# A change to a kernel

A Trainium2 kernel in raw Bass. Each change is traced through the code before it is run; then its result is given, and at the end why.

## The inputs

The reference program's inputs, by name, type and shape:

~~~text
x: float32 [3125, 128]
src: int32 [103125]
dst: int32 [103125]
L0_gnn_Wl1: float32 [128, 128]
L0_gnn_bl1: float32 [128]
L0_gnn_Wr1: float32 [128, 128]
L0_gnn_Wl2: float32 [128, 128]
L0_gnn_bl2: float32 [128]
L0_gnn_Wr2: float32 [128, 128]
L1_gnn_W_self: float32 [128, 128]
L1_gnn_b_self: float32 [128]
L1_gnn_W_neigh: float32 [128, 128]
L1_gnn_b_neigh: float32 [128]
L2_gnn_W_neigh1: float32 [128, 128]
L2_gnn_W_self1: float32 [128, 128]
L2_gnn_b_self1: float32 [128]
L2_gnn_W_neigh2: float32 [128, 128]
L2_gnn_W_self2: float32 [128, 128]
L2_gnn_b_self2: float32 [128]
L2_gnn_W_neigh3: float32 [128, 128]
L2_gnn_W_self3: float32 [128, 128]
L2_gnn_b_self3: float32 [128]
L3_gnn_Wq: float32 [128, 128]
L3_gnn_bq: float32 [128]
L3_gnn_Wk: float32 [128, 128]
L3_gnn_bk: float32 [128]
L3_gnn_Wv: float32 [128, 128]
L3_gnn_bv: float32 [128]
L3_gnn_Wo: float32 [128, 128]
L3_gnn_bo: float32 [128]
L3_gnn_gamma1: float32 [128]
L3_gnn_beta1: float32 [128]
L3_gnn_gamma2: float32 [128]
L3_gnn_beta2: float32 [128]
~~~

## The kernel

This version passes the check below. Parts that the changes do not touch are left out, as marked.

~~~python
from contextlib import ExitStack
import concourse.bass as bass
from concourse import mybir
F32 = mybir.dt.float32
BF16 = mybir.dt.bfloat16
I32 = mybir.dt.int32
ALU = mybir.AluOpType
ACT = mybir.ActivationFunctionType
AX = mybir.AxisListType
ENG = mybir.EngineType
P = 128
N = 3125
E = 103125
D = 128
H = 8
DH = D // H
NT = -(-N // P)
NP = NT * P
NA = 3136
# ... lines 20 to 23 left out
GB = 4
# ... lines 25 to 32 left out
TW = D + H
# ... lines 34 to 37 left out
AHEAD = 4
EARLY = 20
PAD_DST = 4096
PARTS = 3
YW = PARTS * D
PASSES = 7
X_IN = (0, 2, 3, 6)
X_OUT = (2, 3, 6)
S_IN = (1, 2, 3, 4, 5, 6)
# ... lines 47 to 56 stand in the diff
class Num:
    def __init__(self, c, k=None, m=2):
        self.c, self.k, self.m = c, k, m
# ... lines 60 to 63 left out
    def value(self, scale=1):
        return self.c * scale if self.k is None else self.k * (self.m * scale) + self.c * scale
    def slot(self, n=2):
        return self.c % n
    def count(self, engine, sem, held=None):
        if self.c > 0:
            engine.wait_ge(sem, self.value())
            if held is not None:
                engine.sem_inc(held, 1)
    def landed(self, engine, sems, held=None):
        if self.c >= 0:
            n = len(sems)
            turn = (self.c // n + 1) * 16
            engine.wait_ge(sems[self.slot(n)], turn if self.k is None else self.k * (self.m // n * 16) + turn)
            if held is not None:
                engine.sem_inc(held, 1)
class Chain:
    def __init__(self, engine, sem):
        self.engine, self.sem, self.steps, self.turned = engine, sem, 0, 0
    def start(self, ins):
        ins.then_inc(self.sem, 1)
        self.steps += 1
        return self.steps
    def wait(self, number):
        self.engine.wait_ge(self.sem, self.turned + number)
    def settle(self):
        self.engine.wait_ge(self.sem, self.turned + self.steps)
    def step(self, ins):
        self.start(ins)
        self.settle()
# ... lines 94 to 103 left out
        before = chain.steps
# ... lines 105 to 113 left out
        before = chain.steps
# ... lines 115 to 121 left out
def exists(dt, lag):
    assert lag < PEELED
    return dt.k is not None or 0 <= dt.c - lag < NT
def stage(do, dt, lag):
    if exists(dt, lag):
        do(dt - lag)
# ... lines 128 to 132 left out
def program(nc, t):
    with ExitStack() as ctx:
# ... lines 135 to 154 left out
        counts = ctx.enter_context(nc.sbuf_tensor("counts", [P, NT * NA + D], BF16))
# ... lines 156 to 164 left out
class Room:
    def __init__(self, whole, start=0):
        self.whole, self.at = whole, start
    def take(self, name, shape, dt=F32):
# ... lines 169 to 172 left out
        piece = self.whole[0:shape[0], self.at:self.at + units]
        self.at += units + -units % 16
        assert self.at <= NT * NA + D, name
        piece = piece if dt == BF16 else piece.bitcast(dt)
        names = "abcd"[:len(shape) - 1]
        return piece.rearrange(f"p ({' '.join(names)}) -> p {' '.join(names)}", **dict(zip(names[1:], shape[2:])))
def phase(nc, stack, tag="", clear=False):
    handles = []
    def sb(name, shape, dt=F32):
        return stack.enter_context(nc.sbuf_tensor(name + tag, shape, dt))
    def ps(name, n):
        return [stack.enter_context(nc.psum_tensor(f"{name}{i}{tag}", [P, 512], F32)) for i in range(n)]
    def sem(name):
        if not clear:
            return stack.enter_context(nc.semaphore(name + tag))
# ... lines 188 to 195 left out
def build_counts(nc, t, v, counts):
    SB = 2 * GB
    KW = NT * WP
    MID = KW // 2
    with ExitStack() as ctx:
# ... lines 201 to 217 left out
        left = [src_tile[:, 0:SB * P // 2].bitcast(BF16).rearrange("p (s n) -> p s n", s=SB), sb("left", [P, SB, P], BF16)]
# ... lines 219 to 222 left out
                 .rearrange("p (g h n c) -> p g h n c", g=2, h=2, c=4))
        square = key_low[:, :].bitcast(BF16)[:, 0:2 * SB * P].rearrange("p (g s n) -> p g s n", g=2, s=SB)
        STREAM = TB * UB
# ... lines 226 to 234 stand in the diff
        row_base = sb("row_base", [P, CR], I32)
        col_base = sb("col_base", [P, NC], I32)
        row_rel = src_low[:, NC // 2:NC].bitcast(BF16).rearrange("p (g e) -> p g e", g=CR)
# ... lines 238 to 243 left out
        cols = counts[:, 0:NT * NA].rearrange("p (t n) -> p t n", n=NA)
        rows_in, cols_in, starts_out, starts_in = sem("rows_in"), sem("cols_in"), sem("starts_out"), sem("starts_in")
        consts, start_ready, keys_ready = sem("consts"), sem("start_ready"), sem("keys_ready")
        right_ready, mm_done, column_sums = sem("right_ready"), sem("mm_done"), sem("column_sums")
# ... lines 248 to 251 left out
        zero_ready, first_zeroed, act_zeroed, zero_copied = (
            sem(n) for n in ("zero_ready", "first_zeroed", "act_zeroed", "zero_copied"))
        first_in = sem("first_in")
        ident_ready, flat_tested, all_tested, flag_read = (sem(n) for n in ("ident_ready", "flat_tested", "all_tested", "flag_read"))
        held = sem("held")
        block = ctx.enter_context(nc.Block())
        @block.sync
        def _(sp):
# ... lines 260 to 266 left out
            sp.dma_start(base_row[:, :], t["group_first"].rearrange("(a n) -> a n", a=1)).then_inc(bases_in, 16)
            sp.wait_ge(start_ready, 1)
            sp.dma_start(v.base.rearrange("(p g) -> p g", g=CR), start_i[:, :]).then_inc(starts_out, 16)
# ... lines 270 to 276 stand in the diff
            sp.dma_start(v.first_index[:, :], t["src_cols"][:, 0:(GS - 1) * GC]).then_inc(first_in, 16)
            sp.wait_ge(rel_out, 32)
            sp.wait_ge(first_in, 16)
        @block.gpsimd
        def _(pool):
            chain = Chain(pool, pool_steps)
            nc.gpsimd.memset(zero[:, :], 0.0).then_inc(zero_ready, 1)
            chain.step(nc.gpsimd.iota(iota_i[:, :], [[1, KW]], base=-MID, channel_multiplier=0))
# ... lines 285 to 291 stand in the diff
                nc.gpsimd.affine_select(out=v.ident[:, :], in_=v.ident[:, :], compare_op=ALU.not_equal, fill=1.0,
                                        base=0, pattern=[[-1, P]], channel_multiplier=1).then_inc(ident_ready, 1)
            def make_lanes():
# ... lines 295 to 311 left out
            def differences(g):
# ... lines 313 to 315 left out
                nc.gpsimd.tensor_tensor(square[:, g.slot(), :, :].rearrange("p (h c) n -> p h c n", h=2)[:, :, 0:BY_POOL, :],
                                        place.unsqueeze(1).unsqueeze(1).to_broadcast([P, 2, BY_POOL, P]),
                                        lows.unsqueeze(3).to_broadcast([P, 2, BY_POOL, P]), ALU.subtract).then_inc(diff_ready, 1)
# ... lines 319 to 327 left out
        def _(dve):
            chain = Chain(dve, dve_steps)
            nc.vector.memset(zeros_dve, 0.0).then_inc(first_zeroed, 1)
            dve.wait_ge(rows_in, 16)
            chain.step(nc.vector.tensor_reduce(start_f[:, :], dst_rows[:, :, :], AX.X, ALU.min))
            nc.vector.tensor_scalar(start_i[:, :], start_f[:, :], float(NA - WP), None, ALU.min).then_inc(start_ready, 1)
# ... lines 334 to 341 left out
            nc.vector.tensor_tensor(row_rel[:, :, :], dst_rows[:, :, :], row_base[:, :].unsqueeze(2).to_broadcast([P, CR, P]),
                                    ALU.subtract).then_inc(rel_ready, 1)
            nc.vector.tensor_tensor(col_rel[:, :], dst_cols[:, :], col_base[:, :], ALU.subtract).then_inc(rel_ready, 1)
# ... lines 345 to 381 left out
            def turn(k, last=False, flag=False):
                for j in range(UB // GB):
# ... lines 384 to 388 left out
                    _, first = nc.values_load_multi_w_load_instructions(
                        pair_starts[:, :, bass.ds(k * (UB // 2) + j * (GB // 2), GB // 2), 0], engines=(ENG.DVE,), min_val=0,
                        max_val=NA - WP, skip_runtime_bounds_check_because="bounded above by the min, below by the node numbers")
                    for i in range(GB):
                        q = Num(GB * j + i, k, UB)
                        (q + 1).count(dve, mm_done)
                        (q + 1).count(dve, column_sums)
                        window = cols[:, :, bass.ds(first[i % 2 * (GB // 2) + i // 2], WP)]
                        nc.vector.tensor_tensor(window, share[GB * j + i][:, 0:KW].rearrange("p (t w) -> p t w", w=WP), window,
                                                ALU.add).then_inc(column_sums, 1)
# ... lines 399 to 405 stand in the diff
            with dve.Fori(MID_TURN, FLAG_TURN) as k:
                turn(k)
            turn(FLAG_TURN, flag=True)
# ... lines 409 to 412 left out
        def _(act):
            act.wait_ge(zero_ready, 1)
            nc.scalar.activation(zeros_act, zero[:, :].to_broadcast([P, ends[3] - ends[2]]), ACT.Copy).then_inc(act_zeroed, 1)
# ... lines 416 to 428 left out
            def one_hot(g):
                act.wait_ge(squares_ready, g.value(3) + 3)
                if g.c > 1:
                    act.wait_ge(mm_done, (g - 1).value(GB))
                nc.scalar.activation(left[g.slot()][:, :, :], square[:, g.slot(), :, :], ACT.Relu, bias=one[:, :],
                                     scale=-1.0).then_inc(left_ready, 1)
            def step(g):
                two_squares(g + 1)
                one_hot(g)
                other_squares(g + 1)
# ... lines 439 to 448 left out
        def _(pe):
            def turn(k, flag=False):
                for j in range(UB // GB):
                    g = Num(j, k, UB // GB)
                    pe.wait_ge(right_ready, g.value() + 1)
# ... lines 454 to 458 left out
                    for i in range(GB):
                        if flag and j == 1 and i == GB - 1:
                            pe.wait_ge(flag_read, 1)
                        for c in (i // 2 * 2, i // 2 * 2 + 1):
                            ins = nc.tensor.matmul(share[j * GB + i][:, 0:KW], left[j][:, i % 2 * GB + c, :], right[:, j, i % 2, :, c],
                                                   start=c % 2 == 0, stop=c % 2 == 1)
                        ins.then_inc(mm_done, 1)
# ... lines 466 to 470 left out
def dense_layers(nc, t, v, counts, by_edge=False):
    RING = 4
    with ExitStack() as ctx:
        sb, ps, sem = phase(nc, ctx, "_by_edge" if by_edge else "", clear=by_edge)
        def sems(name, n=2):
            return [sem(f"{name}{i}") for i in range(n)]
        y3 = [sb("y_parts0", [P, NT, YW + 2], BF16), sb("y_parts1", [P, NT, YW], BF16)]
# ... lines 478 to 487 left out
        x_in = sb("x_in", [P, RING, D])
# ... lines 489 to 496 left out
        ys = sb("ys", [P, 2, 2 * D])
        rest = sb("rest", [P, D])
        stat = sb("stat", [P, RING, 24])
        z_bank, t_bank, d_bank = ps("z_bank", AHEAD), ps("t_bank", 2), ps("d_bank", 2)
        BN, MV, SS, FAC, CNT, SS2, NRM, CLIP, MAXN, RMAX, LOG1, LOG2, RSTD, NB, VE = (
            slice(0, 6), slice(6, 8), 8, 9, 10, 11, 12, 13, 14, 15, 16, 17, 18, 19, 20)
        w_in, w_q = sems("w_in"), sem("wq_in")
        s_ld, s_st, q_st, h_st = (sems(n) for n in ("s_ld", "s_st", "q_st", "h_st"))
        x_ld, x_st = (sems(n, RING) for n in ("x_ld", "x_st"))
# ... lines 506 to 508 left out
        x_ready, var_ready, rstd_ready, nb_ready = (sem(n) for n in ("x_ready", "var_ready", "rstd_ready", "nb_ready"))
        ss2_ready, norm_ready, clip_ready, fn_ready, fac_ready = (
            sem(n) for n in ("ss2_ready", "norm_ready", "clip_ready", "fn_ready", "fac_ready"))
        h_ready, t_done, hT_ready, d_done, ys_ready, y_ready, s_ready = (
            sem(n) for n in ("h_ready", "t_done", "hT_ready", "d_done", "ys_ready", "y_ready", "s_ready"))
        bias_summed, part_ready, qkv_ready = sem("bias_summed"), sem("part_ready"), sem("qkv_ready")
        z_ld, z_zeroed = (sems("z_ld"), sem("z_zeroed")) if by_edge else (None, None)
        z_in = counts[:, 0:4 * (YW + H)].bitcast(F32).rearrange("p (a n) -> p a n", a=2)
        dve_steps, act_steps, pool_steps, sp_steps = (sem(n) for n in ("p_dve", "p_act", "p_pool", "p_sp"))
        held = sem("held")
# ... lines 519 to 530 left out
        def sync_passes(sp, passes):
# ... lines 532 to 536 left out
            def load(p, dt):
# ... lines 538 to 543 left out
                if p in X_IN:
# ... lines 545 to 550 left out
                    sp.dma_start(x_in[:, k.slot(RING), :], rows(X_SRC[p], dt)).then_inc(x_ld[k.slot(RING)], 16)
# ... lines 552 to 562 left out
            def store_x(p, dt):
                if p in X_OUT:
                    k = nth(X_OUT, p, dt)
                    (k + 1).count(sp, x_ready, held)
                    sp.dma_start(rows(v.x[X_OUT.index(p)], dt), x_in[:, nth(X_IN, p, dt).slot(RING), :]).then_inc(x_st[k.slot(RING)], 16)
# ... lines 568 to 595 left out
            for p in passes:
                if p == 6:
                    sp.wait_ge(z_ready, NT * 5)
                    sp.dma_start(wq, t["L3_gnn_Wq"]).then_inc(w_q, 16)
                    sp.dma_start(bq, t["L3_gnn_bq"].partition_broadcast(P)).then_inc(w_q, 16)
                if p == passes[0] and p:
                    load(p, Num(0))
                def step(dt):
                    first = dt.k is None and dt.c == 0
                    if not (p == 0 and dt.k is None and dt.c < 2):
                        load_next(p, dt)
                    if p and first:
                        sp.wait_ge(d_done, NT * p)
                        sp.wait_ge(s_ready, NT * p)
                        if p < 6:
                            load_weights(p + 1)
                    stage(lambda d: store_x(p, d), dt, LAG[p][0] + 1)
                    stage(lambda d: store_h(p, d), dt, LAG[p][1] + 1)
                    stage(lambda d: store(p, d), dt, min(LAG[p][3] + 2, PEELED - 1))
                    stage(lambda d: store_queries(p, d), dt, PEELED - 1)
# ... lines 616 to 618 left out
            for sem_, n in ((s_st, nth(ALL, 6, Num(NT - 1))), (x_st, nth(X_OUT, 6, Num(NT - 1))), (h_st, Num(NT - 1)),
                            (q_st, Num(NT - 1))):
                for back in range(len(sem_)):
                    (n - back).landed(sp, sem_, held)
        def pool_passes(pool, passes):
# ... lines 624 to 664 left out
            for p in passes:
# ... lines 666 to 670 left out
                def step(dt):
                    new_x, norm, _, last = LAG[p]
                    if p < 6:
                        stage(lambda d: self_term(p, d), dt, last + 1)
                    stage(lambda d: h_norm(p, d), dt, norm)
                    stage(lambda d: deviation(p, d), dt, new_x)
                    stage(lambda d: sum_norm(p, d), dt, 0)
                over_tiles(chain, step, LAG[p][3] + 1)
        def tensor_passes(pe, passes):
# ... lines 680 to 686 left out
            def products(p, dt):
                n = nth(ALL, p, dt)
                (n + 1).count(pe, hT_ready)
                if p < 6:
                    (n - 1).count(pe, ys_ready)
# ... lines 692 to 697 stand in the diff
                if p == 6:
                    ins = nc.tensor.matmul(out_[:, 2 * D:3 * D], hT[:, n.slot(), :], wq, start=True, stop=True)
                ins.then_inc(d_done, 1)
            def bank(p, dt):
                return z_bank[nth(S_IN, p, dt).slot(AHEAD)]
            def product(p, dt, source):
                width = YW + 1 if p == 1 else YW
                return nc.tensor.matmul(bank(p, dt)[:, 0:width], counts[:, bass.ds(dt.value(P) + source * NA, P)],
                                        y3[(p - 1) % 2][:, source, 0:width], start=source == 0, stop=source == NT - 1)
            def source_for_first_tiles(d):
                (d + 1).count(pe, y_ready)
                for n in range(AHEAD):
                    nc.tensor.matmul(z_bank[n][:, 0:YW + 1], counts[:, bass.ds(d.value(NA) + n * P, P)],
# ... lines 711 to 724 stand in the diff
                    for n in range(AHEAD):
                        ins = product(1, Num(n), source)
                        if source == NT - 1:
                            ins.then_inc(z_ready, 1)
            def neighbour_sum(p, dt):
                k = nth(S_IN, p, dt)
                begun = dt.k is None and dt.c < AHEAD
                if by_edge:
                    (k - (AHEAD - 1)).count(pe, z_read)
                    half = (k.c // 2 + 1) * 32
                    pe.wait_ge(z_ld[k.slot()], half if k.k is None else k.k * (k.m // 2 * 32) + half)
# ... lines 736 to 738 left out
                    stage(lambda d: transpose(p, d), dt, TURNED[p])
                    stage(lambda d: products(p, d), dt, TURNED[p])
                    return
# ... lines 742 to 750 stand in the diff
                    ins = product(p, dt, source)
                    if source == NT - 1:
                        ins.then_inc(z_ready, 1)
                    if late:
                        for d, (turn, multiply) in enumerate(late):
                            if dt.c == AHEAD and source == turn:
                                transpose(p, Num(d))
# ... lines 758 to 771 stand in the diff
                        return
                    filling = dt.k is None and NT <= dt.c and 0 < p < 6 and not by_edge
                    if filling and dt.c == NT:
                        begin(p + 1, FILL[p][0])
                    stage(lambda d: transpose(p, d), dt, TURNED[p])
                    if filling:
                        begin(p + 1, FILL[p][1])
                    stage(lambda d: products(p, d), dt, TURNED[p])
                    if filling:
                        begin(p + 1, FILL[p][2])
                    if p == 0 and not by_edge:
# ... lines 783 to 790 stand in the diff
            act.wait_ge(consts, 1)
            if 0 in passes and not by_edge:
                chain.step(nc.scalar.activation(stat[:, 0, LOG1:LOG1 + 1], one[:, :], ACT.Ln))
            def col(n, i):
                return stat[:, n.slot(RING), i:i + 1]
            def turned(p, dt):
# ... lines 797 to 799 left out
                nc.scalar.activation(hT[:, n.slot(), :], t_bank[n.slot()][:, 0:P], ACT.Copy).then_inc(hT_ready, 1)
            def second(p, dt):
                n = nth(ALL, p, dt)
                if p < 6:
# ... lines 804 to 812 stand in the diff
                    if by_edge:
                        nth(ALL, p, dt - 1).count(act, y_ready)
                    else:
                        (dt - 2).landed(act, q_st)
                    nc.scalar.activation(q_part[:, dt.slot(), 0:D], qkv[:, dt.slot(), 2 * D:3 * D], ACT.Copy,
# ... lines 818 to 830 left out
            def next_h(p, dt):
# ... lines 832 to 844 left out
                if p in X_IN:
# ... lines 846 to 848 left out
                    ins = nc.scalar.activation(plain[:, n.slot(), :] if p == 2 else h_out, x_now, ACT.Relu, bias=col(n, NB),
                                               scale=col(n, RSTD))
                    if p != 2:
                        ins.then_inc(h_ready, 1)
# ... lines 853 to 862 left out
            def log_map(p, dt):
                n = nth(ALL, p, dt)
                h_out = h[:, n.slot(), :]
                if p == 2:
                    (dt + 1).count(act, fac_ready)
                    nc.scalar.activation(h_out, plain[:, n.slot(), :], ACT.Copy, scale=col(n, FAC)).then_inc(h_ready, 1)
# ... lines 869 to 881 stand in the diff
                    stage(lambda d: logs(p, d), dt, norm)
                    if p == 6:
                        stage(lambda d: query_part(p, d), dt, last + 2)
                    if not norm:
                        stage(lambda d: next_h(p, d), dt, norm)
                over_tiles(chain, step, LAG[p][3] + 2 * (p == 6))
        def vector_passes(dve, passes):
            chain = dve_chain
            def col(n, i):
                return stat[:, n.slot(RING), i:i + 1]
            def new_out(p, dt):
                n = nth(ALL, p, dt)
                this = out[:, n.slot(), :]
                if p:
                    k = nth(S_IN, p, dt)
                    z = z_bank[k.slot(AHEAD)]
                    k.count(dve, out_ready)
                    (k + 1).count(dve, z_ready)
                    inv_now = inv[:, bass.ds(dt.value(), 1)]
                    if p == 1:
                        chain.step(nc.vector.tensor_scalar(col(n, CNT), z[:, YW:YW + 1], 1.0, None, ALU.max))
                        chain.step(nc.vector.reciprocal(inv_now, col(n, CNT)))
                    nc.vector.tensor_reduce(z_sum[:, :], z[:, 0:YW].rearrange("p (k d) -> p d k", k=PARTS), AX.X,
                                            ALU.add).then_inc(z_read, 1)
                    (k + 1).count(dve, z_read)
                    k.landed(dve, s_ld)
                    if p in (1, 4, 5):
                        (n - 1).count(dve, h_ready)
                    nc.vector.scalar_tensor_tensor(this, z_sum[:, :], inv_now, s_in[:, k.slot(), :], ALU.mult,
                                                   ALU.add).then_inc(out_ready, 1)
            def new_x(p, dt):
                n = nth(ALL, p, dt)
                this = out[:, n.slot(), :]
                if p not in X_IN:
                    return
                k = nth(X_IN, p, dt)
                x_now = x_in[:, k.slot(RING), :]
                if p:
                    kx = nth(X_OUT, p, dt)
                    if p in NORMED:
                        (nth(NORMED, p, dt) + 1).count(dve, power_ready)
                    if p == 3:
                        nc.vector.tensor_scalar(col(n, CLIP), col(n, FAC), 15.0, None, ALU.min).then_inc(clip_ready, 1)
                        chain.step(nc.vector.reciprocal(col(n, RMAX), col(n, FAC)))
                        (nth(SCALED, p, dt) + 1).count(dve, fn_ready)
                        chain.step(nc.vector.tensor_tensor(col(n, FAC), col(n, LOG1), col(n, RMAX), ALU.mult))
                    if p == 6:
                        (nth(S_IN, p, dt) + 1).count(dve, out_ready)
                    k.landed(dve, x_ld)
                    if p == 6:
                        nc.vector.tensor_tensor(x_now, this, x_now, ALU.add).then_inc(x_ready, 1)
                    else:
                        nc.vector.scalar_tensor_tensor(x_now, this, col(n, FAC), x_now, ALU.mult, ALU.add).then_inc(x_ready, 1)
                    (kx + 1).count(dve, x_ready)
                else:
                    k.landed(dve, x_ld)
                chain.step(nc.vector.bn_stats(stat[:, n.slot(RING), BN], x_now))
                dve.sem_inc(held, 1)
                nc.vector.bn_aggr(stat[:, n.slot(RING), MV], stat[:, n.slot(RING), BN]).then_inc(var_ready, 1)
            def norm_bias(p, dt):
                if p not in X_IN:
                    return
                n = nth(ALL, p, dt)
                (nth(X_IN, p, dt) + 1).count(dve, rstd_ready)
                nc.vector.tensor_scalar(col(n, NB), col(n, MV.start), col(n, RSTD), -1.0, ALU.mult, ALU.mult).then_inc(nb_ready, 1)
            def log_argument(p, dt):
                n = nth(ALL, p, dt)
                if p == 2:
                    (dt + 1).count(dve, norm_ready)
                    nc.vector.tensor_scalar(col(n, CLIP), col(n, NRM), 1e-7, 1.0 - 1e-5, ALU.max, ALU.min).then_inc(clip_ready, 1)
                    chain.step(nc.vector.tensor_scalar(col(n, MAXN), col(n, NRM), 1e-7, None, ALU.max))
                    chain.step(nc.vector.reciprocal(col(n, RMAX), col(n, MAXN)))
# ... lines 954 to 959 left out
            def second(p, dt):
# ... lines 961 to 966 left out
                else:
                    part = [q_part[:, dt.slot(), i * D:i * D + D] for i in range(PARTS)]
                    (dt + 1).count(dve, part_ready)
                    chain.step(nc.vector.scalar_tensor_tensor(rest[:, :], qkv[:, dt.slot(), 2 * D:3 * D], float(DH) ** -0.5, part[0],
                                                              ALU.mult, ALU.subtract))
                chain.step(nc.vector.tensor_copy(part[1], rest[:, :]))
                nc.vector.tensor_tensor(part[2], rest[:, :], part[1], ALU.subtract).then_inc(y_ready, 1)
            def biased(p, dt):
                n = nth(ALL, p, dt)
                (n + 1).count(dve, d_done)
                (n - 2).landed(dve, s_st)
                if by_edge:
# ... lines 979 to 1000 stand in the diff
                        stage(lambda d: biased(p, d), dt, last + 1)
                over_tiles(chain, step, LAG[p][3] + 1 + 2 * (p == 6))
        def run(passes):
# ... lines 1004 to 1016 left out
def attention(nc, t, v, counts):
# ... lines 1018 to 1021 left out
    BN, MV, LOG, RSTD = slice(0, 6), slice(6, 8), 8, 9
    with ExitStack() as ctx:
# ... lines 1024 to 1034 left out
        h_in, x_in = room.take("h_in", [P, 2, D]), room.take("x_in", [P, 2, D])
# ... lines 1036 to 1045 left out
        stat = sb("a_stat", [P, 2, 12])
# ... lines 1047 to 1055 left out
        wide_ld, q_ld, h_ld, x_ld = ([sem(f"{n}{i}") for i in range(2)] for n in ("a_wide_ld", "a_q_ld", "a_h_ld", "a_x_ld"))
# ... lines 1057 to 1066 left out
        held = sem("a_held")
# ... lines 1068 to 1076 left out
        def over_steps(step, chain=None, per_turn=0):
# ... lines 1078 to 1090 left out
        def _(sp):
            sp.dma_start(src_cols[:, :], t["src_cols"]).then_inc(src_ld, 16)
            sp.dma_start(first_wide[:, :], t["group_first"].partition_broadcast(P)).then_inc(cols_ld, 16)
            def bases(pair, k=None):
                at = pair * 2 if k is None else k * 2 + pair * 2
                _, regs = nc.values_load_multi_w_load_instructions(
# ... lines 1097 to 1099 left out
            def load_wide(g):
                (g - 1).count(sp, spread_ready, held)
                sp.dma_start(rel_wide[:, g.slot(), :], v.rel_rows[bass.ds(g.value(GE), GE)].partition_broadcast(P)).then_inc(
                    wide_ld[g.slot()], 16)
            def load_queries(g, base):
                if g.c >= 2:
                    sp.wait_ge(q_done, (g - 1).value(GS))
                    sp.sem_inc(held, 1)
                sp.dma_start(queries[:, g.slot(), :], v.query_parts[bass.ds(base, P), :]).then_inc(q_ld[g.slot()], 16)
            def load_h(g, base):
                (g - 1).count(sp, h1_ready, held)
                sp.dma_start(h_in[:, g.slot(), :], v.h[bass.ds(base, P), :]).then_inc(h_ld[g.slot()], 16)
            def load_x(g, base):
                (g - 1).count(sp, res_ready, held)
                sp.dma_start(x_in[:, g.slot(), :], v.x[2][bass.ds(base, P), :]).then_inc(x_ld[g.slot()], 16)
            def store(g, base):
                (g + 1).count(sp, res_ready, held)
                if g.c >= 1:
                    sp.wait_ge(out_st, g.value(16))
                    sp.sem_inc(held, 1)
                sp.dma_start(t["out"][bass.ds(base, P), :], res[:, g.slot(), :]).then_inc(out_st, 16)
# ... lines 1121 to 1151 left out
        def _(pool):
# ... lines 1153 to 1155 left out
            def step(s, g, j):
                if sub(s):
                    (s - (RG - 2)).count(pool, index_ready, held)
                    (s - (RG - 1)).count(pool, msg_done, held)
                    (s - (LEAD_OF_GATHERS - 1)).count(pool, prod_done, held)
                    preloaded = s.k is None and s.c < RG - 1
                    for c in range(GC):
                        column = v.first_index[:, s.c * GC + c:s.c * GC + c + 1] if preloaded else index[:, j, c:c + 1]
                        nc.gpsimd.indirect_dma_start(rows_kv[:, j, c, :], None, v.kv,
                                                     bass.IndirectOffsetOnAxis(column, 0)).then_inc(gathered[j], 16)
# ... lines 1166 to 1178 left out
        def _(act):
# ... lines 1180 to 1189 left out
            def step(s, g, j):
                if sub(s):
                    (s + 1).count(act, clip_done)
                    (s - 2).count(act, agg_done)
                    nc.scalar.activation(msg[:, s.slot(3), :, D:TW], clipped[:, s.slot(), :].rearrange("p (c h) -> p c h", c=GC),
                                         ACT.Exp).then_inc(exp_done, 1)
                if sub(s):
                    (s + 1).count(act, turned)
                    nc.scalar.activation(pick[:, s.slot(3), :, :], p_bank[s.slot()][:, :].rearrange("p (c n) -> p c n", c=GC),
                                         ACT.Copy).then_inc(pick_done, 1)
                if sub(s + (RG - 1)):
                    stage_index(s + (RG - 1), (j - 1) % RG)
                g1, g2 = g - 1, g - 2
                ending = g.k is None and g.c == NG
                if j == (0 if ending else 2) and group(g1):
                    (g1 + 1).count(act, acc_done)
                    (g1 - 1).count(act, h1_ready)
                    nc.scalar.activation(total[:, g1.slot(), :], acc_bank[g1.slot()][:, 0:TW], ACT.Copy).then_inc(total_ready, 1)
                if j == 0 and group(g2):
                    (g2 + 1).count(act, t_done)
                    g2.count(act, c_done)
                    nc.scalar.activation(n2T[:, :], t_bank[:, 0:P], ACT.Identity, bias=beta2[:, :], scale=gamma2[:, :]).then_inc(n2T_ready, 1)
                if j == 3 and group(g1) and not by_power(g1):
                    rstd(g1, 0, var1, rstd1)
                if j == 4 and group(g1) and not by_power(g1):
                    rstd(g1, 1, var2, rstd2)
# ... lines 1216 to 1218 left out
        def _(pe):
# ... lines 1220 to 1222 left out
            def step(s, g, j):
                if sub(s):
# ... lines 1225 to 1228 left out
                    for c in range(GC):
                        for i in range(PARTS):
                            ins = nc.tensor.matmul(q_bank[s.slot()][:, c * P:c * P + P],
# ... lines 1232 to 1235 left out
                    for c in range(GC):
                        ins = nc.tensor.matmul(p_bank[s.slot()][:, c * P:c * P + P],
# ... lines 1238 to 1241 left out
                if sub(s2):
# ... lines 1243 to 1248 left out
                    for c in range(GC):
                        ins = nc.tensor.matmul(acc_bank[ga.slot()][:, 0:TW], pick[:, s2.slot(3), c, :], msg[:, s2.slot(3), c, :],
# ... lines 1251 to 1273 left out
        def _(dve):
# ... lines 1275 to 1337 left out
            def step(s, g, j):
                s1 = s - 1
                if sub(s):
                    turn = (s.c // RG + 1) * 16 * GC
                    dve.wait_ge(gathered[j], turn if s.k is None else s.k * (PAIR // RG * 16 * GC) + turn)
                    (s + 1).count(dve, q_done)
                    nc.vector.tensor_tensor(prod[:, :].rearrange("p (c d) -> p c d", c=GC), q_bank[s.slot()][:, :].rearrange("p (c d) -> p c d", c=GC),
                                            rows_kv[:, j, :, 0:D], ALU.mult).then_inc(prod_done, 1)
                    (s + 1).count(dve, prod_done)
                    nc.vector.tensor_reduce(score[:, s.slot(), :], prod[:, :].rearrange("p (n d) -> p n d", d=DH), AX.X,
                                            ALU.add).then_inc(sum_done, 1)
                if sub(s1):
                    (s1 + 1).count(dve, exp_done)
                    wide = msg[:, s1.slot(3), :, :]
                    nc.vector.tensor_tensor(wide[:, :, 0:D].rearrange("p c (h d) -> p c h d", h=H),
                                            rows_kv[:, (j - 1) % RG, :, D:2 * D].rearrange("p c (h d) -> p c h d", h=H),
                                            wide[:, :, D:TW].unsqueeze(3).to_broadcast([P, GC, H, DH]), ALU.mult).then_inc(msg_done, 1)
                if sub(s):
                    (s + 1).count(dve, sum_done)
                    nc.vector.tensor_scalar(clipped[:, s.slot(), :], score[:, s.slot(), :], -5.0, 5.0, ALU.max, ALU.min).then_inc(clip_done, 1)
                g1, g2 = g - 1, g - 2
                if j == 1 and group(g + 1):
                    spread_queries(g + 1)
                if j == 0 and group(g):
                    shift_nodes(g)
                ending = g.k is None and g.c == NG
                if j == (0 if ending else 3) and group(g1):
                    attended(g1)
                if j == (1 if ending else 2) and group(g2):
                    result(g2)
                if j == (2 if ending else 4) and group(g1):
                    first_norm(g1)
                if j == (3 if ending else 5) and group(g1):
                    second_norm(g1)
            over_steps(step, chain, 2 * 15)
            tail(step)
def add_by_edge(nc, t, v, sb, stack, tag, bank, table=None):
    attend = table is None
    _, _, sem = phase(nc, stack, f"_ge{tag}", clear=True)
# ... lines 1377 to 1387 left out
    same, before = sb("same", [P, P], dt), sb("before", [P, P])
    dup, count = sb("dup", [P, 1]), sb("count", [P, 1])
# ... lines 1390 to 1393 left out
    cols_in, consts, low_ready, zeroed, tables_ready, landed, row_in, staged = (sem(n) for n in ("cols_in", "consts", "low_ready", "zeroed", "tables_ready", "landed", "row_in", "staged"))
    got, clip_ready, exp_ready, msg_ready = (sem(n) for n in ("got", "clip", "exp", "msg"))
    summed, new_ready, dve_steps, pool_steps, held = (sem(n) for n in ("summed", "new", "dve", "pool", "held"))
# ... lines 1397 to 1404 left out
    with nc.Block() as block:
        @block.sync
        def _(sp):
# ... lines 1408 to 1422 left out
        def _(pool):
# ... lines 1424 to 1445 left out
        def _(act):
# ... lines 1447 to 1457 left out
        def _(pe):
# ... lines 1459 to 1467 left out
        def _(dve):
# ... lines 1469 to 1508 left out
def attention_by_edge(nc, t, v, work):
    with ExitStack() as ctx:
# ... lines 1511 to 1515 left out
        with ExitStack() as edge:
# ... lines 1517 to 1520 left out
            with nc.Block() as block:
                @block.sync
                def _(sp):
# ... lines 1524 to 1529 left out
                def _(dve):
# ... lines 1531 to 1535 left out
                def _(pe):
# ... lines 1537 to 1541 left out
                def _(act):
# ... lines 1543 to 1547 left out
def finish(nc, t, v, sums, tag=""):
    with ExitStack() as ctx:
        sb, ps, sem = phase(nc, ctx, tag)
        RING = 4
# ... lines 1552 to 1557 left out
        h_in, x_in = sb("f_h", [P, RING, D]), sb("f_x", [P, RING, D])
# ... lines 1559 to 1567 left out
        stat = sb("f_stat", [P, 2, RING, 12])
        BN, MV, VE, RSTD = slice(0, 6), slice(6, 8), 8, 9
        a_bank, b_bank, c_bank = ps("fa_bank", 2), ps("fb_bank", 2), ps("fc_bank", 2)
        w_in, consts = sem("f_w_in"), sem("f_consts")
        h_ld, x_ld, st = sems("f_h_ld"), sems("f_x_ld"), sems("f_st")
# ... lines 1573 to 1575 left out
        var_ready, rstd_ready = ([sem(f"f_{n}{i}") for i in range(2)] for n in ("var_ready", "rstd_ready"))
        dve_steps, pool_steps, act_steps, sp_steps = (sem(f"f_{n}") for n in ("dve", "pool", "act", "sp"))
        held = sem("f_held")
# ... lines 1579 to 1593 left out
            def step(dt):
                stage(load_h, dt, 0)
                stage(load_x, dt, 1)
                stage(store, dt, LAST)
# ... lines 1598 to 1626 left out
            def step(dt):
                stage(deviation(0), dt, FIRST)
                stage(scale, dt, SECOND + 1)
                stage(result, dt, LAST)
                stage(deviation(1), dt, SECOND)
# ... lines 1632 to 1650 left out
            def step(dt):
                stage(transpose_values, dt, 0)
                stage(transpose_normed, dt, SECOND + 1)
                stage(product, dt, SECOND + 1)
# ... lines 1655 to 1665 left out
            def step(dt):
                stage(relu, dt, LAST)
                stage(copy, dt, SECOND + 1)
# ... lines 1669 to 1761 left out
~~~

## The check

Each version is built for the chip and then run in the instruction-level simulator with its race detector on. The run must end, and the outputs must be finite and agree with the reference within bounds. A version can fail by a data race, a semaphore race, a deadlock, NaN or inf, wrong values, a read of memory that it has not written, or a refusal by the build. The simulator fills memory that was never written with NaN and refuses most reads of bytes that still belong to an earlier tile. The race detector takes semaphore waits and drains, with what follows from them, as order. Queue order serves between TensorE's matmuls and transposes, except in the row-tile case below; on another engine it does not order a compute instruction's write after an earlier compute instruction's read, whatever the distance. It also counts as data races, when nothing orders them, two engines on one PSUM bank and 32-partition quadrant, reads included; two matmuls from different row tiles of one tiling mode into one bank and quadrant; and two Pool instructions in which different Q7 cores both read or both write the same 16 partitions, the cores being counted from each operand's start partition. A wait on an engine's compute instruction covers its earlier compute instructions. Most reads of SBUF or PSUM bytes last written under another tensor's name are refused, padding included.

## Change 1, to the kernel above

~~~diff
--- before.py
+++ after.py
@@ -47,10 +47,11 @@
 NORMED = (1, 2, 3)
 LAG = {0: (0, 1, 0, 2), 1: (0, 1, 0, 3), 2: (1, 2, 3, 3), 3: (1, 2, 0, 2), 4: (0, 0, 0, 1), 5: (0, 0, 0, 1), 6: (0, 1, 0, 1)}
 SCALED = (2, 3)
-FILL = {1: (4, 5, 10), 2: (16, 4, 14), 3: (12, 4, 16), 4: (10, 4, 8), 5: (10, 4, 8)}
+FILL = {1: (4, 5, 10), 2: (16, 4, 14), 3: (12, 4, 16), 4: (16, 4, 20), 5: (16, 4, 20)}
 TURNED = {0: 2, 1: 3, 2: 3, 3: 2, 4: 1, 5: 1, 6: 2}
-TURN_AT = {1: (17, 24), 2: (20, 24), 3: (17, 24), 4: (17, 24), 5: (17, 24), 6: (6, 13)}
-LATE_TURNS = {1: ((14, 18), (22, 24)), 2: ((24, 24), (24, 24)), 3: ((24, 24), (24, 24), (24, 24))}
+TURN_AT = {1: (17, 24), 2: (20, 24), 3: (21, 24), 4: (17, 24), 5: (17, 24), 6: (6, 13)}
+LATE_TURNS = {1: ((14, 20), (22, 24)), 2: ((12, 18), (24, 24)), 3: ((16, 21), (24, 24), (24, 24))}
+LATE_TURN = 21
 EPS_LN = 1e-05
 class Scratch:
     pass
@@ -226,9 +227,10 @@
         key_b = src_cols[:, :].bitcast(BF16)[:, 0:NC]
         low_b = src_cols[:, :].bitcast(BF16)[:, NC:2 * NC]
         test = sb("test", [P, 2, NC], BF16)
-        words, ends = counts[:, :].bitcast(F32), (0, 3584, 6144, 22272, (NT * NA + D) // 2)
+        words, ends = counts[:, :].bitcast(F32), (0, 3584, 10752, 30208, (NT * NA + D) // 2)
         zeros_dve, zeros_copied, zeros_act, zeros_pool = (words[:, a:b] for a, b in zip(ends, ends[1:]))
         is_edge, col_over, pair_over = dst_cols[:, :].bitcast(F32), test[:, 1, :], pair_rel
+        ZERO_PIECES = 8
         MID_TURN, FLAG_TURN = 12, 20
         iota_i = test[:, 0, 0:2 * KW].bitcast(I32)
         worst = sb("worst", [P, 4])
@@ -270,7 +272,8 @@
             sp.wait_ge(starts_out, 16)
             sp.dma_start(starts[:, :], v.base.partition_broadcast(P)).then_inc(starts_in, 16)
             sp.wait_ge(first_zeroed, 1)
-            sp.dma_start(zeros_copied, zeros_dve[:, 0:ends[2] - ends[1]]).then_inc(zero_copied, 16)
+            for n in range(2):
+                sp.dma_start(zeros_copied[:, n * ends[1]:n * ends[1] + ends[1]], zeros_dve).then_inc(zero_copied, 16)
             sp.wait_ge(rel_ready, 2)
             sp.dma_start(v.rel_rows.rearrange("(p e) -> p e", p=P), src_low[:, NC // 2:NC].bitcast(BF16)).then_inc(rel_out, 16)
             sp.dma_start(v.rel_cols, col_rel[:, :]).then_inc(rel_out, 16)
@@ -285,7 +288,10 @@
             chain.step(nc.gpsimd.tensor_copy(iota_b[:, :], iota_i[:, :]))
             chain.step(nc.gpsimd.tensor_copy(iota_wide[:, :, :], iota_b[:, :].unsqueeze(2).to_broadcast([P, KW, 4])))
             nc.gpsimd.memset(one[:, :], 1.0).then_inc(consts, 1)
-            nc.gpsimd.memset(zeros_pool, 0.0).then_inc(column_sums, 2)
+            piece = (ends[4] - ends[3]) // ZERO_PIECES
+            for n in range(ZERO_PIECES):
+                ins = nc.gpsimd.memset(zeros_pool[:, n * piece:n * piece + piece], 0.0)
+            ins.then_inc(column_sums, 2)
             pool.wait_ge(keys_ready, 1)
             def make_ident():
                 chain.step(nc.gpsimd.memset(v.ident[:, :], 0.0))
@@ -399,7 +405,7 @@
             sides(Num(0))
             dve.wait_ge(first_zeroed, 1)
             dve.wait_ge(act_zeroed, 1)
-            dve.wait_ge(zero_copied, 16)
+            dve.wait_ge(zero_copied, 32)
             with dve.Fori(0, MID_TURN) as k:
                 turn(k)
             gather_fails()
@@ -692,6 +698,8 @@
                 else:
                     if dt.k is None and dt.c < 2:
                         pe.wait_ge(ys_ready, NT * 6)
+                    if dt.k is None and dt.c == 0:
+                        pe.wait_ge(w_q, 32)
                     (dt - 1).count(pe, qkv_ready)
                 out_ = d_bank[n.slot()]
                 ins = nc.tensor.matmul(out_[:, 0:2 * D], hT[:, n.slot(), :], weights[p % 2][:, :], start=True, stop=True)
@@ -711,14 +719,18 @@
                                      y3[0][:, bass.ds(d.value(), 1), 0:YW + 1].rearrange("p a d -> p (a d)"),
                                      start=d.k is None and d.c == 0, stop=False)
             begun_products = [0] * (PASSES + 1)
+            begun_sources = [[0] * AHEAD for _ in range(PASSES + 1)]
             def begin(p, number):
                 for i in range(begun_products[p], min(begun_products[p] + number, AHEAD * EARLY)):
-                    n, source = divmod(i, EARLY)
+                    source, n = (i, 0) if i < EARLY else divmod(i - EARLY, AHEAD - 1)
+                    n += i >= EARLY
                     if source == 0:
                         (nth(S_IN, p, Num(n)) - (AHEAD - 1)).count(pe, z_read)
+                    if i == 0:
                         pe.wait_ge(y_ready, NT * (p - 1) + EARLY)
                     product(p, Num(n), source)
                     begun_products[p] = i + 1
+                    begun_sources[p][n] = source + 1
             def finish_first_pass(first):
                 for source in range(first, NT):
                     pe.wait_ge(y_ready, source + 1)
@@ -742,9 +754,9 @@
                 if begun and p == 1:
                     return
                 late = LATE_TURNS.get(p, ()) if dt.k is None and dt.c <= AHEAD else ()
-                if not begun:
+                first = begun_sources[p][dt.c] if begun else 0
+                if first == 0:
                     (k - (AHEAD - 1)).count(pe, z_read)
-                first = EARLY if begun else 0
                 for source in range(first, NT):
                     if begun and dt.c == 0:
                         pe.wait_ge(y_ready, NT * (p - 1) + source + 1)
@@ -758,14 +770,12 @@
                             if dt.c == AHEAD and source == multiply:
                                 products(p, Num(d))
                         continue
-                    if source == max(first, TURN_AT[p][0]):
+                    if source == max(first, LATE_TURN if begun else 0, TURN_AT[p][0]):
                         stage(lambda d: transpose(p, d), dt, TURNED[p])
-                    if source == max(first + 4, TURN_AT[p][1]):
+                    if source == max(first + 4, TURN_AT[p][1]) or (begun and source == NT - 1):
                         stage(lambda d: products(p, d), dt, TURNED[p])
             for p in passes:
                 weights_landed(pe, p)
-                if p == 6:
-                    pe.wait_ge(w_q, 32)
                 def step(dt):
                     if p and (dt.k is not None or dt.c < NT):
                         neighbour_sum(p, dt)
@@ -783,8 +793,6 @@
                         stage(source_for_first_tiles, dt, PEELED - 1)
                 if p == 1 and not by_edge:
                     finish_first_pass(NT + TURNED[0] - PEELED + 1)
-                if p > 1 and not by_edge:
-                    begin(p, AHEAD * EARLY)
                 over_tiles(chain, step, TURNED[p])
         def scalar_passes(act, passes):
             chain = act_chain
@@ -804,9 +812,9 @@
                     (n + 1).count(act, d_done)
                     (n - 1).count(act, s_ready)
                     (n - 1).count(act, y_ready)
-                    chain.step(nc.scalar.activation(ys[:, n.slot(), :], d_bank[n.slot()][:, 0:2 * D], ACT.Copy))
                     nc.scalar.activation(y3[p % 2][:, bass.ds(dt.value(), 1), 0:D].rearrange("p a d -> p (a d)"),
-                                         ys[:, n.slot(), 0:D], ACT.Copy).then_inc(ys_ready, 1)
+                                         d_bank[n.slot()][:, 0:D], ACT.Copy)
+                    nc.scalar.activation(ys[:, n.slot(), :], d_bank[n.slot()][:, 0:2 * D], ACT.Copy).then_inc(ys_ready, 1)
             def query_part(p, dt):
                 if p == 6:
                     (dt + 1).count(act, qkv_ready)
@@ -869,13 +877,13 @@
             for p in passes:
                 def step(dt):
                     new_x, norm, log, last = LAG[p]
-                    if p in (0, 6):
+                    if p in (0, 1, 6):
                         stage(lambda d: turned(p, d), dt, TURNED[p])
                     stage(lambda d: log_map(p, d), dt, log)
                     if norm:
                         stage(lambda d: next_h(p, d), dt, norm)
                     stage(lambda d: tanh(p, d), dt, new_x)
-                    if p not in (0, 6):
+                    if p not in (0, 1, 6):
                         stage(lambda d: turned(p, d), dt, TURNED[p])
                     stage(lambda d: second(p, d), dt, last)
                     stage(lambda d: sum_squares(p, d), dt, 0)
@@ -979,22 +987,45 @@
                     (dt - 2).landed(dve, q_st)
                 chain.step(nc.vector.tensor_tensor(qkv[:, dt.slot(), 0:2 * D], d_bank[n.slot()][:, 0:2 * D], bias[p % 2][:, :], ALU.add))
                 nc.vector.tensor_tensor(qkv[:, dt.slot(), 2 * D:3 * D], d_bank[n.slot()][:, 2 * D:3 * D], bq, ALU.add).then_inc(qkv_ready, 1)
+            def input_step(dt):
+                last = LAG[0][3] + 1
+                if exists(dt, 0):
+                    dt.landed(dve, x_ld)
+                    seen = chain.start(nc.vector.bn_stats(stat[:, dt.slot(RING), BN], x_in[:, dt.slot(RING), :]))
+                if exists(dt, last):
+                    split = dt - last
+                    parts = [y3[0][:, bass.ds(split.value(), 1), i * D:i * D + D].rearrange("p a d -> p (a d)") for i in range(PARTS)]
+                    split.count(dve, y_ready)
+                    (split + 1).count(dve, ys_ready)
+                    left = chain.start(nc.vector.tensor_tensor(rest[:, :], ys[:, split.slot(), 0:D], parts[0], ALU.subtract))
+                if exists(dt, 0):
+                    chain.wait(seen)
+                    dve.sem_inc(held, 1)
+                    nc.vector.bn_aggr(stat[:, dt.slot(RING), MV], stat[:, dt.slot(RING), BN]).then_inc(var_ready, 1)
+                if exists(dt, last):
+                    chain.wait(left)
+                    second_part = chain.start(nc.vector.tensor_copy(parts[1], rest[:, :]))
+                stage(lambda d: norm_bias(0, d), dt, LAG[0][1])
+                if exists(dt, last):
+                    chain.wait(second_part)
+                    nc.vector.tensor_tensor(parts[2], rest[:, :], parts[1], ALU.subtract).then_inc(y_ready, 1)
             for p in passes:
                 if p == 6:
                     weights_landed(dve, p)
                     dve.wait_ge(w_q, 32)
                 def step(dt):
+                    if p == 0:
+                        input_step(dt)
+                        return
                     x, norm, log, last = LAG[p]
                     stage(lambda d: log_factor(p, d), dt, log)
-                    if p == 0:
-                        stage(lambda d: new_x(p, d), dt, x)
                     if norm > x:
                         stage(lambda d: norm_bias(p, d), dt, norm)
+                    stage(lambda d: new_out(p, d), dt, 0)
+                    stage(lambda d: log_argument(p, d), dt, norm)
                     if x:
                         stage(lambda d: new_x(p, d), dt, x)
-                    stage(lambda d: new_out(p, d), dt, 0)
-                    stage(lambda d: log_argument(p, d), dt, norm)
-                    if p and not x:
+                    if not x:
                         stage(lambda d: new_x(p, d), dt, x)
                     stage(lambda d: second(p, d), dt, last + 1 + 2 * (p == 6))
                     if p == 6:
~~~

### Trace

1. Hunks in order.
 - FILL for 4 and 5, TURN_AT[3], LATE_TURNS and the new LATE_TURN = 21: where PE issues begun products, transposes and products.
 - `ends`, ZERO_PIECES: the split of `counts` for zeroing.
 - SP: two zero DMAs on `zero_copied`.
 - Pool: eight memsets, `column_sums` on the last.
 - DVE: waits `zero_copied` 32.
 - PE `products`: the `w_q` 32 wait moves here.
 - PE `begin`: new order of (bank, source), `begun_sources`, the y_ready wait only at i == 0.
 - PE `neighbour_sum`: `first` per bank, new transpose and product positions; pass-start `w_q` wait removed.
 - PE: `begin(p, AHEAD * EARLY)` at pass start removed.
 - ACT `second`: y3 part 0 straight from `d_bank`, then `ys`.
 - ACT step: `turned` first in pass 1 too.
 - DVE: `input_step` for pass 0; `new_out` and `log_argument` before `new_x`.

2. Zeroing. NT*NA+D = 78528, so the last end is 39264. zeros_copied is 10752-3584 = 7168 words = 2*3584, covered by n = 0, 1. zeros_pool is 9056 = 8*1132 exactly. zeros_act is 19456 words, below ScalarE's 64K free limit, and its source broadcast uses ends[3]-ends[2]. Two DMAs share a semaphore, but the wait is for the full 32, and only the full count says that all data landed. The Pool semaphore on the last memset covers the earlier ones. No gap or overlap.

3. `w_q`. Do any PE matmuls read `wq` before the wait? Only `products(6, ...)` does; tile 0 comes first with k None and waits 32. SP issues the loads after z_ready NT*5, which PE reaches in pass 5. The moved wait covers its reader.

4. ACT `second`. Both activations read `d_bank`, and the second increments `ys_ready`, which covers the first. DVE reads y3 part 0 after `ys_ready`; PE reuses the bank after `(n - 1).count(pe, ys_ready)`. The y3[p%2] bytes were last read by pass p-1 matmuls, earlier in PE order than the product counted by `d_done`. Ordered.

5. `input_step`. `rest` is rewritten while the previous tile's `parts[2]` might still read it? `split.count(dve, y_ready)` waits for that tile. bn_aggr after `chain.wait(seen)`, the copy after `chain.wait(left)`, the subtraction after `chain.wait(second_part)`: each read after write has its wait. A cycle? DVE step dt waits ys of dt-3, from ACT step dt-1, whose `next_h` needs norm_bias(dt-2) of DVE step dt-1. That lies behind, so no cycle.

6. DVE reorder. In passes 2 and 3 new_out(dt) writes the out slot of dt-2. new_x(dt-2) read it in step dt-1 and then waited on `x_ready`; ACT's squares are covered by the `power_ready` wait there. The hazard is closed.

7. ACT pass 1, `turned` first. Step 3 waits for transpose(0), which PE issues in step 4 at source 14; that transpose needs h(0) of ACT step 1 and PE step 4 needs z_read of tile 0. Product 0 at source 20 needs that hT. No cycle. Pass 2 late turns: transpose(0) at 12 needs `log_map(0)`, first in ACT step 3; product at 18. Pass 3: transpose(0) at 16, product at 21, then tiles 1 and 2 at 24, where `z_ready` was already attached. These move forward.

8. i = 0..19 go to tile 0. i = 20.. give (source, 1+n): i=20 is tile 1 source 0, i=22 is tile 3 source 0, i=79 is tile 3 source 19. Each bank's source 0 has `start` and waits z_read. In pass 1's tail (49 products) i=22 needs z_read 25, so DVE must have reached new_out(1,24). That needs h of tile 22 and y of tile 19; products through tile 22 are already issued at dt=25. Satisfiable.

9. How many are begun for pass 6? FILL[5] = (16, 4, 20), and the tail has TURNED[5] = 1 step: the last step is NT-1+TURNED, which agrees with `finish_first_pass(NT + TURNED[0] - PEELED + 1)`. So dt=25 issues 16+4+20 = 40. Tile 0 gets 20 sources. The other 20 split over three banks: six full rounds, then source 6 on tiles 1 and 2. begun_sources[6] = [20, 7, 7, 6]. Nothing tops these up, as the pass-start `begin(p, AHEAD * EARLY)` is gone.

10. Positions in pass 6 for begun tiles, TURN_AT[6] = (6, 13), TURNED[6] = 2, no LATE_TURNS entry. Tiles 0 and 1 have no d = dt-2, so both stages do nothing. Tile 2: first = 7.
 - Transpose: `source == max(first, LATE_TURN if begun else 0, TURN_AT[p][0])` = max(7, 21, 6) = 21.
 - Products: `source == max(first + 4, TURN_AT[p][1])` = max(11, 13) = 13, and again at `begun and source == NT - 1`, 24.
 Thus products(6, 0) is issued at source 13, before transpose(6, 0) at source 21.

11. Is that wait satisfiable? products begins with `(n + 1).count(pe, hT_ready)`, n = nth(ALL, 6, Num(0)) = 150, so it waits for 151. The only producer is ACT `turned`, one increment per tile. Passes 0..5 give 150; the 151st is turned(6, 0), which reads the `t_bank` output of PE's transpose(6, 0). That transpose stands behind the stuck wait in PE's own stream. PE cannot pass it.

12. Do passes 4 and 5 have the same inversion? Their TURN_AT is (17, 24): transpose at 21, product at 24, once. Passes 2 and 3 take the late branch for tiles 0..4. With the former uniform first = 20, pass 6 had transpose at 20 and product at 24, so the inversion is new. Even with one more tail step in pass 5 (64 begun), tile 2 would have first = 15 and a product at 19, still below 21.

13. Could the fallback run instead? The main pass 6 is emitted with by_edge false, and `neighbour_sum` leaves early only for by_edge. The early product has no guard.

14. Weighing. The inner part of `transpose` and the `over_tiles` body are left out, but the order on PE and the single producer of `hT_ready` are in print. The stall is certain on every schedule; no race was found in the earlier passes. The forecast is that PE stops in pass 6, tile 2, source 13, waiting for hT_ready 151, with ACT waiting for the transpose: a deadlock.

Verdict before the run: it deadlocks (chance of passing: 4 in 100).

### Result

The version deadlocked.

~~~text
DeadlockException: Deadlock detected!
simulate(): machine quiescent with 6 timeline(s) still parked — deadlock:
  Core 0: PE waits for ACT, ACT waits for PE.
  The program has branches, so an instruction said to be still to come may never run.
  Core 0: PE is stuck at I-8480 (EventSemaphore, just before kernel.py:705): hT_ready (Sem136) is 150 and must be >= 151. ACT I-10525 (Activation, kernel.py:808) would add 1, but comes 1 instruction after I-10524, where ACT is stuck; 8 more instructions would add to it.
  Core 0: ACT is stuck at I-10524 (EventSemaphore, just before kernel.py:808): t_done (Sem135) is 150 and must be >= 151. PE I-8493 (Matmult, kernel.py:692) would add 1, but comes 12 instructions after I-8480, where PE is stuck; 8 more instructions would add to it.
  Core 0: PL is stuck at I-3574 (EventSemaphore, just before kernel.py:656): var_ready (Sem126) is 77 and must be >= 78. DVE I-12796 (BNStatsAggregate, kernel.py:948) would add 1, but comes 7 instructions after I-12785, where DVE is stuck; 6 more instructions would add to it.
  Core 0: DVE is stuck at I-12785 (TensorReduce, kernel.py:912): z_ready (Sem120) is 127 and must be >= 128. PE I-8496 (Matmult, kernel.py:713) would add 1, but comes 15 instructions after I-8480, where PE is stuck; 6 more instructions would add to it.
  Core 0: SP is stuck at I-2445 (EventSemaphore, just before kernel.py:549): out_ready (Sem122) is 127 and must be >= 128. DVE I-12788 (TensorScalarPtr, kernel.py:918) would add 1, but comes 2 instructions after I-12785, where DVE is stuck; 6 more instructions would add to it.
~~~

## Trying a fix

Steps 10 and 11 found it: PE at I-8480 wants `hT_ready` 151, ACT wants `t_done` 151 from the later I-8493. The changed products condition set it off, and source 24 would repeat the call. Begun tiles need exactly one position, `NT - 1`, behind the transpose at 21.

~~~diff
--- before.py
+++ after.py
@@ -773,5 +773,5 @@
                     if source == max(first, LATE_TURN if begun else 0, TURN_AT[p][0]):
                         stage(lambda d: transpose(p, d), dt, TURNED[p])
-                    if source == max(first + 4, TURN_AT[p][1]) or (begun and source == NT - 1):
+                    if source == (NT - 1 if begun else max(first + 4, TURN_AT[p][1])):
                         stage(lambda d: products(p, d), dt, TURNED[p])
             for p in passes:
~~~

Tiles 2 and 3 of pass 6 now issue their transpose at source 21 and their products once, at 24, after the `z_ready` increment. Passes 4 and 5 already had 24 only, and tiles not begun keep their positions, so `d_done` counts each tile once. The risk is a race or wrong value in the reordered pass starts or in attention, which the stall kept out of reach; the traced waits make that unlikely. Chance of passing: 88 in 100.

The patched version passed the check.

The run confirms that with one product position for begun tiles the stall is gone, and that nothing behind it fails the check; the patched version was not run on a chip. The patch cures the fault: the product follows its transpose and is issued once. The first paragraph of the fix misplaces the trigger: the added `or` clause only repeats the call at source 24. The early call at source 13 comes from `max(first + 4, TURN_AT[p][1])`, which the change left as it was, once `first` fell to 7 while `LATE_TURN` held the transpose back to 21. Nor is `NT - 1` the only position that would do: a single call at any source from 21 on stands behind the transpose. It adds no wait and takes back no other part of the change. The printed code shows no other place to mend. The hunks passed together; none was tested alone.

## Why change 1 failed

One in-order PE stream cannot pass a wait whose increment depends on its own later instruction; the code decides this. Before the change `first` was 20 for every begun tile, which put the transpose at 20 and the product at 24, so the order held whatever TURN_AT gave. The Trainium skill's page on debugging hangs lists unsatisfiable semaphore waits as a cause, so a chip would hang too (not run).

The trace in hindsight. The forecast was right. Steps 10 and 11 decided it, and step 9's count of 40, with 7 sources for tile 2, recounts correctly. Step 6 rested partly on left-out lines for ACT's squares and the producer of `power_ready`; steps 10 and 11 left the inside of `transpose` open, and the message settles that by naming the PE and ACT instructions that wait for each other. The stop came in pass 6, so the zeroing and the earlier passes were got through, and the patched version keeps those edits and passes. Step 13 is too broad where it says that `neighbour_sum` leaves early only for by_edge: the code also has `if begun and p == 1:` with a `return`. That does not touch pass 6, so the forecast stands.

To carry over. When prefetched work becomes uneven across tiles and issue points are computed from its count, evaluate each pair of points (transpose, then product) for every begun tile with its real `first`, and check that the producer comes earlier in the same engine's stream and that the consumer is issued only once.
